# A change to a kernel

A Trainium2 kernel in raw Bass. Each change is traced through the code before it is run; then its result is given, and at the end why.

## The inputs

The reference program's inputs, by name, type and shape:

~~~text
x: float32 [1250, 512]
src: int32 [20000]
dst: int32 [20000]
edge_attr_8: float32 [20000, 8]
edge_type_2: int32 [20000]
edge_weight: float32 [20000]
L0_gnn_weight: float32 [512, 512]
L0_gnn_bias: float32 [512]
L1_gnn_basis1: float32 [30, 512, 512]
L1_gnn_att1: float32 [2, 30]
L1_gnn_gate_w1: float32 [2, 512, 1]
L1_gnn_root1: float32 [512, 512]
L1_gnn_bias1: float32 [512]
L1_gnn_basis2: float32 [30, 512, 512]
L1_gnn_att2: float32 [2, 30]
L1_gnn_gate_w2: float32 [2, 512, 1]
L1_gnn_root2: float32 [512, 512]
L1_gnn_bias2: float32 [512]
L2_gnn_W: float32 [512, 512]
L2_gnn_b: float32 [512]
L3_gnn_Wq: float32 [512, 512]
L3_gnn_bq: float32 [512]
L3_gnn_Wk: float32 [512, 512]
L3_gnn_bk: float32 [512]
L3_gnn_Wv: float32 [512, 512]
L3_gnn_bv: float32 [512]
L3_gnn_Wo: float32 [512, 512]
L3_gnn_bo: float32 [512]
~~~

## The kernel

This version passes the check below. Parts that the changes do not touch are left out, as marked.

~~~python
from contextlib import ExitStack
import concourse.bass as bass
from concourse import mybir
F32 = mybir.dt.float32
F16 = mybir.dt.float16
BF16 = mybir.dt.bfloat16
I32 = mybir.dt.int32
ALU = mybir.AluOpType
ACT = mybir.ActivationFunctionType
AX = mybir.AxisListType
P = 128
NODES = 1250
NT = -(-NODES // P)
NN = NT * P
D = 512
FT = D // P
EDGES = 20000
EC = 125
CH = EDGES // EC
# ... lines 20 to 26 left out
CW = 32
TT = NN // CW
MA = 4
MH = CW * MA
PIECES = [(0, 512), (512, 1024), (1024, NN)]
HOTS = 8
FIXED = 4
MORE = 2
BIG = 1e30
QUADS = 2
RB = 256
# ... lines 38 to 41 left out
REAL = [(0, 512), (512, 1024), (1024, NODES)]
MIXES = P // 4
BC = 8
GC = 2
# ... lines 46 to 54 left out
M0 = 8
def gnn_resnorm(nc, a, out):
    ctx = ExitStack()
    with ctx:
        def sb(name, shape, dt):
            return ctx.enter_context(nc.sbuf_tensor(name, shape, dt))
        def sem(name):
            return ctx.enter_context(nc.semaphore(name))
# ... lines 63 to 75 left out
        R3 = sb("R3", [P, RELS * FT * NN], F32)
        W = sb("W", [P, 3, FT, D], F32)
        ident = sb("ident", [P, P], F32)
        ident16 = sb("ident16", [P, P], F16)
        ones = sb("ones", [P, P], F32)
        ones16 = sb("ones16", [P, P], F16)
        b16 = sb("b16", [P, 2, D], F16)
        attbd = sb("attbd", [P, 2, RELS, FT], F32)
        stat = sb("stat", [P, 16], F32)
        gw16 = sb("gw16", [P, 2, 2, FT, RELS], F16)
        gate = sb("gate", [P, NT, RELS], F32)
        qkb = sb("qkb", [DK, 2, HEADS], F32)
        w_b = W[:, :, :, :].rearrange("p a b c -> p (a b c)")
# ... lines 89 to 91 left out
        r3 = R3[:, :]
        CT = R1[:, :].rearrange("p (r k n) -> p r k n", r=2, k=NT)
        A16 = r2.bitcast(F16).rearrange("p (q k n) -> p q k n", q=2, k=NT)
        own = XX[:, :].bitcast(F16).rearrange("p (c m w) -> p c m w", c=CH, m=MA)
        hot = r3[:, 0:HOTS * NN // 2].bitcast(F16).rearrange("p (s r) -> p s r", s=HOTS)
        stage16 = r3[:, HOTS * NN // 2:HOTS * NN // 2 + 4 * NN // 2].bitcast(F16).rearrange("p (s r) -> p s r", s=4)
        assert HOTS * NN // 2 == NT * D and NT * D + FT * D <= RELS * FT * NN
        o = 0
        def in_w(n):
            nonlocal o
# ... lines 102 to 117 stand in the diff
            o += n
            assert o <= NT * NN
            return r1f[:, o - n:o]
        src_i = tmp(CH).bitcast(I32)
        dst_i = tmp(CH).bitcast(I32)
        typ_i = tmp(CH).bitcast(I32)
        wgt = tmp(CH)
        dcm_i = tmp(2 * EC).bitcast(I32).rearrange("p (g e) -> p g e", g=2)
        dcm = tmp(2 * EC).rearrange("p (g e) -> p g e", g=2)
        ext = tmp(4)
        diag4 = tmp(4 * HALF).rearrange("p (q c) -> p q c", q=4)
        crow = tmp(4 * HALF)
        ramp = tmp(CH)
        inside = tmp(CH)
        cond = tmp(CH)
        val = tmp(CH)
        bound = tmp(2)
        lohi = tmp(2)
        tabi = tmp(3).bitcast(I32)
        upper = tmp(TT)
        attin = tmp(2 * RELS)
        jmask = tmp(FT)
        jp = tmp(2)
        jpi = tmp(2).bitcast(I32)
        visits = tmp(1)
        rowf = tmp(CH)
        parts_i = tmp(CH).bitcast(I32)
        parts = tmp(CH)
        part_col = tmp(CH)
# ... lines 147 to 152 stand in the diff
            "p (g h q n) -> p g h q n", g=2, q=2, h=2)
        XTP = r3[:, 0:NT * D].rearrange("p (k f n) -> p k f n", k=NT, f=FT)
        W0P = r3[:, NT * D:NT * D + FT * D].rearrange("p (f n) -> p f n", f=FT)
        o = 0
        eq = r2[:, o:o + CH * CW // 2].bitcast(F16).rearrange("p (c w) -> p c w", c=CH)
        o += CH * CW // 2
        valA = r2[:, o:o + CH * MA // 2].bitcast(F16).rearrange("p (c m) -> p c m", m=MA)
        o += CH * MA // 2
        brow = r2[:, o:o + 2 * D].rearrange("p (a n) -> p a n", a=2)
        assert o + 2 * D <= NT * NN - 16 * D
        XT16 = XX[:, NT * D:].bitcast(F16).rearrange("p (q f n) -> p q f n", q=2, f=FT)
        W16 = w_b.bitcast(F16).rearrange("p (s q f n) -> p s q f n", s=3, q=2, f=FT)
        SUP = r3[:, 0:NT * D].bitcast(F16).rearrange("p (q k f) -> p q k f", q=2, k=NT)
        Z = r3.bitcast(F16).rearrange("p (r q k f) -> p r q k f", r=RELS, q=2, k=NT)
        def four(region, at):
            return region[:, at:at + 4 * D].rearrange("p (t n) -> p t n", t=4)
# ... lines 169 to 175 stand in the diff
        def BASIS(m):
            return BASIS_FIRST[m % 4] if m < M0 else BASIS_1[m % 4] if m < MIXES else BASIS_2[m % 2]
        def WST(m):
            return (wst_first if m < M0 else wst_1 if m < MIXES else wst_2)[:, m // 2 % 2, :, :, :]
# ... lines 180 to 186 left out
        bhl = r2[:, o:o + BC * HEADS].bitcast(F16).rearrange("p (c m) -> p c m", c=BC)
        o += BC * HEADS
        bramp = r2[:, o:o + GC * EC // 2].bitcast(F16)
        BM = r2[:, 0:GC * BC * EC // 2].bitcast(F16).rearrange("p (c e) -> p c e", c=BC)
        BMW = r2[:, GC * BC * EC // 2:GC * BC * EC].bitcast(F16).rearrange("p (c e) -> p c e", c=BC)
# ... lines 192 to 217 left out
        first = kept(BC)
# ... lines 219 to 257 left out
        assert 6 * BW <= half
        NB = len(BR)
        Wo = W[:, 2, :, :]
        PS = ctx.enter_context(nc.psum_tensor("PS", [P, 8, 512], F32))
        def mm_out(b, n, m=P):
            return PS[0:m, b, 0:n]
# ... lines 264 to 274 left out
        own_made = sem("own_made")
        hot_made = sem("hot_made")
        more_made = sem("more_made")
        more_used = sem("more_used")
# ... lines 279 to 288 stand in the diff
        jmask_made = sem("jmask_made")
        attbd_made = sem("attbd_made")
        minus_made = sem("minus_made")
        x_in = sem("x_in")
# ... lines 293 to 303 left out
        wl_made = sem("wl_made")
# ... lines 305 to 387 left out
        def tile_ranges(eng, t4):
            ap = tab[:, bass.ds(t4 * 4, 4)]
            _, vals = nc.values_load_multi_w_load_instructions(ap, engines=(eng.engine,), min_val=0,
                                                                max_val=2 ** 31 - 1)
            ranges = []
            for p in vals:
                first = within((p >> 8) & 255, 0, CH - FIXED - 1)
                end = within(first + (p & 255) + FIXED, FIXED + 1, CH)
                ranges.append((first, end, eng.snap(p >> 16)))
            return ranges
        def flat(ap):
            return ap.rearrange("p a b -> p (a b)")
# ... lines 400 to 421 left out
        def mixes_of(i):
            return range(min(M0 + 3 * i, MIXES), min(M0 + 3 * i + 3, MIXES))
# ... lines 424 to 430 left out
        def _(sp):
# ... lines 432 to 442 left out
            for n, name in enumerate(BIASES):
                sp.dma_start(brow[32 * (n % 4):32 * (n % 4) + 2, n // 4, :],
                             a[name].rearrange("(u n) -> u n", u=1).broadcast_to([2, D])).then_inc(small_in, 16)
            def load_basis(m):
                layer, s = divmod(m, MIXES)
                landed = basis2_in[m % 2] if layer else basis_in[m % 4]
                sp.dma_start(BASIS(m).rearrange("p c n -> p (c n)"), a[f"basis{layer + 1}_s"][s]).then_inc(landed, 16)
            def mixed(m):
                ahead = 2 if m >= MIXES else 4
                if m % MIXES < MIXES - ahead:
                    sp.wait_ge(w_done, m + 1)
                    load_basis(m + ahead)
            sp.wait_ge(tab_out, 1)
            sp.dma_start(tab_d[0, :].rearrange("(t k) -> t k", k=1), tabi[0:TT, 0:1]).then_inc(tab_out, 16)
            sp.wait_ge(tab_out, 17)
            sp.dma_start(tab, tab_d).then_inc(tab_in, 16)
            for m in range(M0 - 4):
                mixed(m)
            for lo in (0, NT // 2):
                sp.wait_ge(sup_made, lo + NT // 2)
# ... lines 463 to 480 stand in the diff
                        sp.dma_start(W16[:, r, q, :, :],
                                     w_d[layer][FT * r:FT * (r + 1), :, q, :].rearrange("j p n -> p j n")).then_inc(
                                         w_in[layer], 16)
            def load_whole(n, name):
# ... lines 485 to 496 stand in the diff
            weights_in(0)
            sp.wait_ge(o_done, NT)
            load_whole(0, "root1")
            sp.dma_start(bdst_c[0:HALF, :, :], a["dst_c"].rearrange("(g c) e -> c g e", g=2)).then_inc(b_in, 16)
# ... lines 501 to 504 left out
            for m in range(2):
                load_basis(MIXES + m)
# ... lines 507 to 522 left out
            sp.wait_ge(w_stored, 64 * MIXES)
# ... lines 524 to 572 left out
        def _(pool):
# ... lines 574 to 578 left out
            pool.iota(jpi[:, 0:1], [[0, 1]], base=0, channel_multiplier=1).then_inc(const, 1)
            pool.memset(ident[:, :], 0.0).then_inc(const, 1)
            pool.memset(ident16[:, :], 0.0).then_inc(const, 1)
# ... lines 582 to 586 left out
            for m in (ident, ident16):
                pool.affine_select(out=m[:, :], in_=m[:, :], compare_op=ALU.not_equal, fill=1.0,
                                   base=0, pattern=[[-1, P]], channel_multiplier=1).then_inc(const, 1)
            pool.affine_select(out=upper, in_=upper, compare_op=ALU.is_ge, fill=0.0,
                               base=0, pattern=[[1, TT]], channel_multiplier=-1).then_inc(const, 1)
            pool.memset(zero, 0.0).then_inc(zero_made, 1)
            pool.wait_ge(zero_made, 1)
            def zeros(n):
                cells = bias_d[0:DUMP, :].rearrange("(n p s) h -> n p (s h)", n=ZF, p=P)
                if n < ZS:
                    pool.dma_start(cells[n].rearrange("p (a b) -> p a b", b=NN),
                                   zero.rearrange("p (u n) -> p u n", u=1).broadcast_to([P, 2, NN])).then_inc(
# ... lines 599 to 619 left out
            for b in range(BATCHES):
# ... lines 621 to 624 left out
                for c in range(b * BC, (b + 1) * BC):
                    if c and c % GC == 0:
                        pool.wait_ge(scattered, 16 * c)
                    pool.indirect_dma_start(bias_d, bass.IndirectOffsetOnAxis(ap=idx[0:EC, c:c + 1], axis=0),
                                            attr[0:EC, c, :], None, bounds_check=DUMP + GC * P - 1, oob_is_err=True,
                                            compute_op=ALU.add).then_inc(scattered, 16)
# ... lines 631 to 633 left out
        def _(dve):
            V = nc.vector
            chain = [0]
            def step(ins):
                chain[0] += 1
                ins.then_inc(vs, 1)
                dve.wait_ge(vs, chain[0])
# ... lines 641 to 646 stand in the diff
            V.memset(PS[:, 2, :], 0.0)
            V.memset(PS[:, 5, :], 0.0).then_inc(ps_zero, 1)
            dve.wait_ge(ends_in, 16)
            step(V.tensor_copy(dcm[0:HALF, :, :], dcm_i[0:HALF, :, :]))
            V.tensor_reduce(ext[0:HALF, 0:2], dcm[0:HALF, :, :], AX.X, ALU.min)
# ... lines 652 to 655 left out
            step(V.tensor_scalar(flat(base[0:EC, :, :]), iota16[0:EC, 0:TT], float(NN), None, ALU.mult))
            V.tensor_scalar(bound[0:TT, 0:1], pidx[0:TT, :], float(CW), None, ALU.mult)
            step(V.tensor_scalar(bound[0:TT, 1:2], pidx[0:TT, :], float(CW), float(CW - 1), ALU.mult, ALU.add))
            step(V.tensor_scalar(ramp[0:TT, :], iota16[0:TT, 0:CH], -1.0, float(CH), ALU.mult, ALU.add))
            dve.wait_ge(ext_t, 1)
            step(V.tensor_copy(crow[0:TT, :], mm_out(0, 4 * HALF, TT)))
            step(V.tensor_scalar(inside[0:TT, :], crow[0:TT, 0:CH], bound[0:TT, 1:2], None, ALU.is_le))
            step(V.scalar_tensor_tensor(cond[0:TT, :], crow[0:TT, CH:2 * CH], bound[0:TT, 0:1], inside[0:TT, :],
                                        ALU.is_ge, ALU.mult))
            step(V.tensor_tensor(val[0:TT, :], cond[0:TT, :], ramp[0:TT, :], ALU.mult))
            step(V.tensor_reduce(lohi[0:TT, 0:1], val[0:TT, :], AX.X, ALU.max))
# ... lines 667 to 672 left out
            V.scalar_tensor_tensor(visits[0:TT, :], lohi[0:TT, 1:2], -float(FIXED), lohi[0:TT, 0:1], ALU.add,
                                   ALU.subtract).then_inc(ready, 1)
# ... lines 675 to 691 left out
            step(V.tensor_tensor(valA[0:EC, :, 2], wgt[0:EC, :], valA[0:EC, :, 3], ALU.subtract))
            dve.wait_ge(ext_t, 2)
            step(V.tensor_tensor(bound[0:TT, 0:1], PS[0:TT, 3, 0:1], lohi[0:TT, 1:2], ALU.subtract))
            step(V.tensor_scalar(bound[0:TT, 0:1], bound[0:TT, 0:1], float(CH), None, ALU.add))
            V.tensor_copy(tabi[0:TT, 0:1], bound[0:TT, 0:1])
            V.tensor_copy(tabi[0:TT, 1:2], lohi[0:TT, 0:1])
            step(V.tensor_copy(tabi[0:TT, 2:3], visits[0:TT, :]))
            for k in range(2):
                step(V.tensor_scalar(tabi[0:TT, 0:1], tabi[0:TT, 0:1], 8, None, ALU.logical_shift_left))
                step(V.tensor_tensor(tabi[0:TT, 0:1], tabi[0:TT, 0:1], tabi[0:TT, k + 1:k + 2], ALU.bitwise_or))
            V.tensor_copy(inside[0:TT, 0:1], visits[0:TT, :]).then_inc(tab_out, 1)
            step(V.tensor_tensor(eq[0:EC, :, :],
                                 part_col[0:EC, :].rearrange("p (c u) -> p c u", u=1).broadcast_to([EC, CH, CW]),
                                 iota16[0:EC, 0:CW].rearrange("p (u w) -> p u w", u=1).broadcast_to([EC, CH, CW]),
                                 ALU.is_equal))
            V.tensor_copy(rowf[0:EC, 0:1], rowf[0:EC, 0:1]).then_inc(ready, 1)
            V.tensor_tensor(own[0:EC, 0:CH, :, :],
                            eq[0:EC, 0:CH, :].rearrange("p c (u w) -> p c u w", u=1).broadcast_to(
                                [EC, CH, MA, CW]),
                            valA[0:EC, 0:CH, :].rearrange("p c (m u) -> p c m u", u=1).broadcast_to(
# ... lines 712 to 753 stand in the diff
            step(V.tensor_reduce(lowrow, ident[:, :].rearrange("p (g u) -> p g u", u=32)[:, :, 1], AX.X, ALU.add))
# ... lines 755 to 772 stand in the diff
                                PS[:, 6 + i % 2, :].rearrange("p (a b) -> p a b", a=FT),
                                XT16[:, 0, :, i * P:(i + 1) * P], ALU.subtract).then_inc(xt_made, 1)
            def mixed_low(m):
                h = m % 2
                dve.wait_ge(wh_made, m + 1)
                V.tensor_tensor(WST(m)[:, h, 1, :], mm_out(MIXED(m), D), WST(m)[:, h, 0, :],
                                ALU.subtract).then_inc(wl_made, 1)
            def split_low(n):
                src, slot = SPLITS[n]
                dve.wait_ge(w16h_made, n + 1)
                V.tensor_tensor(W16[:, slot, 1, :, :], src, W16[:, slot, 0, :, :], ALU.subtract).then_inc(w16_made, 1)
            def norm(s, i):
                dve.wait_ge(o_done, s * NT + i + 1)
                z = mm_out(4 + i % 2, D)
                x = X[:, i, :]
                if s == 3:
                    V.scalar_tensor_tensor(x, z, dis[:, i:i + 1], x, ALU.mult, ALU.add).then_inc(o_used, 1)
                else:
                    V.tensor_tensor(x, z, x, ALU.add).then_inc(o_used, 1)
# ... lines 792 to 796 left out
                V.tensor_scalar(x, x, mv[:, 0:1], rstd, ALU.subtract, ALU.mult).then_inc(x_made, 1)
                dve.wait_ge(x_made, NORMS[s] * NT + i + 1)
            def z_low(s, k):
                for r in range(ZRELS[s]):
# ... lines 801 to 803 left out
                    V.scalar_tensor_tensor(Z[:, r, 1, k, :], mm_out(zi % 2, D), scale, Z[:, r, 0, k, :], ALU.mult,
                                           ALU.subtract).then_inc(zl_made, 1)
# ... lines 806 to 815 left out
            for k in range(1, NT):
                z_low(1, k)
                if k == 2:
# ... lines 819 to 821 left out
                    V.scalar_tensor_tensor(bdf[0:HALF, :, :], bdf[0:HALF, :, :], float(NN), bsf[0:HALF, :, :],
                                           ALU.mult, ALU.add).then_inc(keyc_made, 1)
                    V.tensor_copy(bkey[0:EC, :], bdst_t[0:EC, :])
                    step(V.tensor_copy(btf[0:EC, :], bsrc_t[0:EC, :]))
                    V.scalar_tensor_tensor(bkey[0:EC, :], bkey[0:EC, :], float(NN), btf[0:EC, :],
                                           ALU.mult, ALU.add).then_inc(bkey_made, 1)
# ... lines 828 to 840 left out
                if k == 7:
                    dve.wait_ge(bmb_done, 1)
                    V.tensor_tensor(attr[0:EC, :, :], attr[0:EC, :, :],
                                    PS[0:EC, 6, 0:HEADS].rearrange("p (u h) -> p u h", u=1).broadcast_to(
                                        [EC, CH, HEADS]), ALU.subtract).then_inc(bdiff_made, 1)
            def matched(b, lows=()):
# ... lines 847 to 851 left out
                four = [EC, BC // GC, GC, GC * EC]
# ... lines 853 to 868 left out
                V.scalar_tensor_tensor(bhl[0:EC, :, HEADS:], attr[0:EC, cs, :], BSCALE, bhl[0:EC, :, 0:HEADS],
                                       ALU.mult, ALU.subtract).then_inc(bhl_made, 1)
# ... lines 871 to 881 left out
            def summed_low(b):
                cs = slice(b * BC, (b + 1) * BC)
                dve.wait_ge(bsh_made, b + 1)
                V.tensor_tensor(attr[0:EC, cs, :],
                                PS[0:EC, 0, 0:16 * BC].rearrange("p (c m) -> p c m", c=BC)[:, :, HEADS:],
                                attr[0:EC, cs, :], ALU.add).then_inc(bsl_made, 1)
# ... lines 888 to 900 left out
            def summed_counts(i):
# ... lines 902 to 905 left out
                V.tensor_tensor(blk, blk, ident16[:, :], ALU.add).then_inc(csum_made, 1)
# ... lines 907 to 916 left out
            V.tensor_copy(degs, PS[:, 3, 32:32 + NT]).then_inc(deg_copied, 1)
# ... lines 918 to 927 left out
            V.tensor_scalar(negative, ident16[0:DK, 0:DK], -1.0, None, ALU.mult).then_inc(negative_made, 1)
            for i in range(NT):
                norm(3, i)
                blk = CT[:, 0, i, i * P:(i + 1) * P]
                V.tensor_tensor(blk, blk, ident16[:, :], ALU.subtract).then_inc(loops_out, 1)
# ... lines 933 to 938 left out
            def neighbours(i):
                dve.wait_ge(mt_done, i + 1)
                V.tensor_scalar(nmask[:, i, 0:NODES], TURNED(i)[:, 0:NODES], 0.0, -BIG, ALU.is_equal, ALU.mult).then_inc(
# ... lines 942 to 954 left out
            def max_turned(q):
                dve.wait_ge(mxt_done, q + 1)
                V.tensor_scalar(mxT[0:NT * 4, q, :], mm_out(BANK_OF("m", q), P, NT * 4), -1.0 / MSCALE, None, ALU.mult).then_inc(
# ... lines 958 to 986 left out
            def inverted(rb, q, half):
                lo, hi = half * RB // 2, min((half + 1) * RB // 2, width(rb))
                dve.wait_ge(den_read, rb + 1)
                V.reciprocal(rden[:, q, lo:hi], rden[:, q, lo:hi]).then_inc(rden_made, 1)
# ... lines 991 to 998 left out
            def residual(i):
                dve.wait_ge(p_done, i + 1)
                V.tensor_tensor(X[:, i, :], mm_out(7, D), X[:, i, :], ALU.add).then_inc(r_made, 1)
# ... lines 1002 to 1032 left out
        def _(act):
            S = nc.scalar
            for i in range(2):
                act.dma_start(attin[0:BJ, RELS * i:RELS * (i + 1)], a[f"att{i + 1}_r"]).then_inc(att_in, 16)
            for i in range(2):
                lo, hi = i * NT // 2, (i + 1) * NT // 2
                act.dma_start(XTP[:, lo:hi, :, :].rearrange("p k f n -> p (k f n)"),
                              a["xt"][:, lo * D:hi * D]).then_inc(xtp_in[i], 16)
# ... lines 1041 to 1044 left out
            for j in range(4):
                act.sem_inc(stored[j], 48)
            act.sem_inc(evicted, 2)
# ... lines 1048 to 1053 left out
            def mix_stored(g):
                layer, s = 2 * g // MIXES, 2 * g % MIXES
                act.wait_ge(wl_made, 2 * g + 2)
                for c in range(4):
                    dst = w_d[layer].rearrange("j (s c) q n -> c j s q n", c=4)
                    act.dma_start(dst[c, :, s:s + 2, :, :],
                                  WST(2 * g)[32 * c:32 * c + RELS * FT, :, :, :]).then_inc(w_stored, 16)
            def first_high(i):
                act.wait_ge(sup_done, i + 1)
                S.activation(SUPS[:, 0, i, :], mm_out(6 + i % 2, D), ACT.Copy).then_inc(suph_made, 1)
            def first_low(i):
                act.wait_ge(sup_less, i + 1)
                S.activation(SUPS[:, 1, i, :], mm_out(6 + i % 2, D), ACT.Copy).then_inc(sup_made, 1)
            def first_mix_high(m):
# ... lines 1068 to 1070 left out
                S.activation(WST(m)[:, m % 2, 0, :], mm_out(MIXED(m), D), ACT.Copy).then_inc(wh_made, 1)
            def first_mix_low(m):
                act.wait_ge(w_less, m + 1)
                S.activation(WST(m)[:, m % 2, 1, :], mm_out(MIXED(m), D), ACT.Copy).then_inc(wl_made, 1)
                if m % 2:
                    mix_stored(m // 2)
            for i in range(NT + 1):
# ... lines 1078 to 1080 left out
                    first_low(i - 1)
                if i >= 2:
                    if i - 2 < M0:
                        first_mix_high(i - 2)
                    if i >= 3:
# ... lines 1086 to 1116 stand in the diff
                             PS[:, 6 + i % 2, :].rearrange("p (a b) -> p a b", a=FT), ACT.Copy).then_inc(xth_made, 1)
            def mixed_high(m):
                g, h = m // 2, m % 2
                if h == 0 and m % MIXES >= 4:
                    act.wait_ge(w_stored, 64 * (g - 1))
                act.wait_ge(w_done, m + 1)
                S.activation(WST(m)[:, h, 0, :], mm_out(MIXED(m), D), ACT.Copy).then_inc(wh_made, 1)
                if h == 0 and m % MIXES and m != M0:
                    mix_stored(g - 1)
            def split_high(n):
# ... lines 1127 to 1130 left out
                elif n in (2, 3):
                    act.wait_ge(zz_done, Z0[3])
                elif n == 4:
                    act.wait_ge(o_done, 3 * NT)
                elif n == 5:
                    act.wait_ge(zz_done, Z0[3] + NT)
                S.activation(W16[:, slot, 0, :, :], src, ACT.Copy).then_inc(w16h_made, 1)
            def deviation(s, i):
                act.wait_ge(var_made, NORMS[s] * NT + i + 1)
                S.activation(std, mv[:, 1:2], ACT.Sqrt, bias=eps).then_inc(std_made, 1)
            def gates_opened(layer, lo, hi):
                act.wait_ge(gate_done, layer * NT + hi)
                if layer:
                    act.wait_ge(zl_made, Z0[2])
                S.activation(gate[:, lo:hi, :].rearrange("p a b -> p (a b)"), PS[:, 3, RELS * lo:RELS * hi],
                             ACT.Sigmoid).then_inc(gate_made, 1)
                act.wait_ge(gate_made, 2 * layer + 1 + (lo > 0))
            def z_high(s, k):
                for r in range(ZRELS[s]):
                    zi = Z0[s] + k * ZRELS[s] + r
                    act.wait_ge(zz_done, zi + 1)
                    scale = dis[:, k:k + 1] if s == 3 else gate[:, k, r:r + 1]
                    S.activation(Z[:, r, 0, k, :], mm_out(zi % 2, D), ACT.Copy, scale=scale).then_inc(zh_made, 1)
            for i in range(NT):
                for m in mixes_of(i):
# ... lines 1156 to 1163 stand in the diff
            transposed(1, NT - 1)
            z_high(1, 1)
            gates_opened(0, ZBATCH, NT)
            for k in range(2, NT):
# ... lines 1168 to 1170 left out
                if k == 7:
                    act.wait_ge(bdiff_made, 1)
                    S.activation(attr[0:EC, :, :], attr[0:EC, :, :], ACT.Exp).then_inc(bexp_made, 1)
            def hidden(i):
# ... lines 1175 to 1177 left out
                S.activation(HT, mm_out(4 + i % 2, D), ACT.Relu).then_inc(h_made, 1)
            def summed_high(b):
                act.wait_ge(bsum_done, b + 1)
                S.activation(attr[0:EC, b * BC:(b + 1) * BC, :],
                             PS[0:EC, 0, 0:16 * BC].rearrange("p (c m) -> p c m", c=BC)[:, :, 0:HEADS],
                             ACT.Copy).then_inc(bsh_made, 1)
# ... lines 1184 to 1211 left out
            S.activation(dis, degs, ACT.Sqrt).then_inc(dis_sqrt, 1)
# ... lines 1213 to 1227 left out
            def high_part(g):
                o_, which, p_ = g // 6, g // 3 % 2, g % 3
                lo, hi = PIECES[p_]
# ... lines 1231 to 1237 left out
            def low_part(g):
                o_, which, p_ = g // 6, g // 3 % 2, g % 3
                lo, hi = PIECES[p_]
# ... lines 1241 to 1247 left out
            def value(i):
                act.wait_ge(v_done, i + 1)
                S.activation(VA[:, i, :, :].rearrange("p h e -> p (h e)"), mm_out(BANK_OF("v", i), D),
                             ACT.Copy).then_inc(v_made, 1)
# ... lines 1252 to 1270 left out
            def y_kept(rb, q):
# ... lines 1272 to 1274 left out
                S.activation(yT[:, 2 * q:2 * q + 2, rb * RB:rb * RB + w],
                             PS[:, 4 + q, :].rearrange("p (e r) -> p e r", e=2)[:, :, 0:w], ACT.Copy).then_inc(y_read, 1)
# ... lines 1277 to 1289 left out
            def deviations(k, lo, hi):
                act.wait_ge(stats_made, hi)
                S.activation(rstds[:, lo:hi], mvs[:, lo:hi, 1], ACT.Sqrt, bias=eps).then_inc(std4_made, 1)
# ... lines 1293 to 1295 left out
        def _(pe):
            T = nc.tensor
# ... lines 1298 to 1301 left out
            def mix(m):
                layer = m // MIXES
                if layer:
                    pe.wait_ge(basis2_in[m % 2], 16 * ((m - MIXES) // 2 + 1))
                else:
                    pe.wait_ge(basis_in[m % 4], 16 * (m // 4 + 1))
                if m >= 2:
                    pe.wait_ge(wl_made, m - 1)
# ... lines 1310 to 1314 left out
            def first_mix_less(m):
                pe.wait_ge(wh_made, m + 1)
                T.matmul(mm_out(MIXED(m), D), minus16[:, :], WST(m)[:, m % 2, 0, :], start=False, stop=True,
                         skip_group_check=True).then_inc(w_less, 1)
# ... lines 1319 to 1326 left out
            def first_less(i):
                pe.wait_ge(suph_made, i + 1)
                T.matmul(mm_out(6 + i % 2, D), minus16[:, :], SUPS[:, 0, i, :], start=False, stop=True,
                         skip_group_check=True).then_inc(sup_less, 1)
            pe.wait_ge(w0_in, 16)
            pe.wait_ge(minus_made, 1)
            for i in range(NT + 1):
                if i < NT:
                    first_support(i)
                if i == 1:
                    pe.wait_ge(ready, 2)
                    T.matmul(mm_out(3, 1, TT), upper[0:TT, :], visits[0:TT, :], start=True, stop=True).then_inc(ext_t, 1)
# ... lines 1339 to 1343 left out
                if i >= 2:
                    if i - 2 < M0:
                        mix(i - 2)
                    if i >= 3:
                        first_mix_less(i - 3)
            pe.wait_ge(wl_made, M0)
# ... lines 1350 to 1359 stand in the diff
                    return ins
                def fixed(m):
                    pe.wait_ge(hot_made, t4 * 16 + (FIXED * j + m + 1))
                    return visit(lo + m, lambda p0, p1: hot[0:EC, FIXED * (j % 2) + m, p0:p1], m == 0)
                pe.wait_ge(evicted, t4 * 4 + (j + 1))
                fixed(0)
                with pe.Fori(lo + FIXED, hi) as c:
                    v = c + off
# ... lines 1368 to 1382 stand in the diff
                else:
                    pe.wait_ge(x_made, {1: 0, 3: 1, 4: 2}[n] * NT + i + 1)
                if (n - 1) * NT + i >= 2:
                    pe.wait_ge(xt_made, (n - 1) * NT + i - 1)
                for f in range(FT):
                    src = HT[:, f * P:(f + 1) * P] if n == 2 else X[:, i, f * P:(f + 1) * P]
                    ins = T.transpose(PS[:, 6 + i % 2, f * P:(f + 1) * P], src, ident[:, :])
                ins.then_inc(xt_done, 1)
            def gates(layer, i):
# ... lines 1392 to 1396 left out
                for n, (p, q) in enumerate(THREE):
                    for f in range(FT):
                        ins = T.matmul(PS[:, 3, RELS * i:RELS * (i + 1)], XT16[:, p, f, i * P:(i + 1) * P],
# ... lines 1400 to 1415 left out
            def out_tile(s, i, mixes=()):
# ... lines 1417 to 1424 left out
                if s == 0:
                    terms = [(A16[:, p, k, rows], SUP[:, q, k, :]) for p, q in THREE for k in range(NT)]
                    terms.append((one, bias))
                elif s == 3:
                    terms = [(CT[:, 0, k, rows], Z[:, 0, q, k, :]) for k in range(NT) for q in range(2)]
                else:
                    terms = [(XT16[:, p, f, rows], W16[:, 2, q, f, :]) for p, q in THREE for f in range(FT)]
                    terms.append((one, bias))
                    terms += [(CT[:, r, k, rows], Z[:, r, q, k, :]) for k in range(NT) for r in range(RELS)
                              for q in range(2)]
                every = len(terms) // (len(mixes) + 1)
                for n, (lhs, rhs) in enumerate(terms):
                    ins = T.matmul(mm_out(4 + i % 2, D), lhs, rhs, start=n == 0, stop=n == len(terms) - 1)
                    if mixes and n % every == every - 1 and n < len(terms) - 1:
                        mix(mixes.pop(0))
# ... lines 1440 to 1446 stand in the diff
                out_tile(0, i, mixes_of(i))
                if i >= 2:
                    turn(1, i - 2)
                if i >= 3:
# ... lines 1451 to 1459 left out
            for k in range(2, NT):
                z_tile(1, k)
                if k == 4:
                    pe.wait_ge(bmax_made, 1)
                    T.transpose(mm_out(7, EC, HEADS), bmax[0:EC, :], ident[0:EC, 0:EC]).then_inc(bmt_done, 1)
# ... lines 1465 to 1544 left out
            def queries_keys(g):
                o_, which, p_ = g // 6, g // 3 % 2, g % 3
                lo, hi = PIECES[p_]
# ... lines 1548 to 1553 left out
            def less_high(g):
                o_, which, p_ = g // 6, g // 3 % 2, g % 3
                lo, hi = PIECES[p_]
                pe.wait_ge(qkh_made, g + 1)
                for e in range(2):
                    ins = T.matmul(PS[DK * e:DK * (e + 1), BANK_OF("q", g), 0:hi - lo], negative,
                                   (QHH, KHL)[which][0:DK, 2 * o_ + e, lo:hi], start=False, stop=True,
                                   skip_group_check=True)
                ins.then_inc(ql_done, 1)
            def values(i):
# ... lines 1564 to 1570 left out
                T.matmul(mm_out(bank, D), one, bias, start=False, stop=True).then_inc(v_done, 1)
# ... lines 1572 to 1585 left out
            def max_turned(q):
                turn_free("m", q)
                pe.wait_ge(mxk_made, q + 1)
                T.transpose(mm_out(BANK_OF("m", q), P, NT * 4), mxk[:, q, :], ident[:, :]).then_inc(mxt_done, 1)
# ... lines 1590 to 1662 left out
            def projected(i):
# ... lines 1664 to 1669 left out
                T.matmul(mm_out(7, D), one, bias, start=False, stop=True).then_inc(p_done, 1)
# ... lines 1671 to 1731 left out
~~~

## The check

Each version is built for the chip and then run in the instruction-level simulator with its race detector on. The run must end, and the outputs must be finite and agree with the reference within bounds. A version can fail by a data race, a semaphore race, a deadlock, NaN or inf, wrong values, a read of memory that it has not written, or a refusal by the build. The simulator fills memory that was never written with NaN and refuses most reads of bytes that still belong to an earlier tile. The race detector takes semaphore waits and drains, with what follows from them, as order. Queue order serves between TensorE's matmuls and transposes, except in the row-tile case below; on another engine it does not order a compute instruction's write after an earlier compute instruction's read, whatever the distance. It also counts as data races, when nothing orders them, two engines on one PSUM bank and 32-partition quadrant, reads included; two matmuls from different row tiles of one tiling mode into one bank and quadrant; and two Pool instructions in which different Q7 cores both read or both write the same 16 partitions, the cores being counted from each operand's start partition. A wait on an engine's compute instruction covers its earlier compute instructions. Most reads of SBUF or PSUM bytes last written under another tensor's name are refused, padding included.

## Change 1, to the kernel above

~~~diff
--- before.py
+++ after.py
@@ -102,16 +102,14 @@
             o += n
             assert o <= 3 * FT * D
             return w_b[:, o - n:o]
-        ah = [in_w(NN) for b in range(2)]
-        al = [in_w(NN // 2).bitcast(F16) for b in range(2)]
-        key = in_w(CH)
+        o = 8 * D
         base = in_w(TT).rearrange("p (t u) -> p t u", u=4)
         iota16 = in_w(NN // 2).bitcast(F16)
         tab = in_w(TT)[0:1, :].bitcast(I32)
-        assert o >= 2 * FT * D
-        zero = in_w(NN)
+        fix16 = in_w(P // 2).bitcast(F16)
+        zero = r3[:, NT * D + 2 * NN + CH:NT * D + 3 * NN + CH]
         more = zero.bitcast(F16).rearrange("p (s r) -> p s r", s=MORE)
-        minus16 = in_w(P // 2).bitcast(F16)
+        key = r3[:, NT * D + 2 * NN:NT * D + 2 * NN + CH]
         o = 0
         def tmp(n):
             nonlocal o
@@ -147,6 +145,7 @@
         over = tmp(CH)
         gw = tmp(2 * FT * RELS).rearrange("p (i f r) -> p i f r", i=2, f=FT)
         lowrow = tmp(1)
+        minus16 = tmp(P // 2).bitcast(F16)
         assert o <= 6 * NN // 2 + NN // 4
         SUPS = r1f[:, NT * NN - NT * D:NT * NN].bitcast(F16).rearrange("p (q k f) -> p q k f", q=2, k=NT)
         wst_first = r1f[:, NT * NN // 2 - 4 * D:NT * NN // 2].bitcast(F16).rearrange(
@@ -169,7 +168,7 @@
         def staged(region, at):
             return region[:, at:at + 4 * D].bitcast(F16).rearrange("p (g h q n) -> p g h q n", g=2, q=2, h=2)
         BASIS_FIRST = [four(r2, NT * NN - (4 - n) * 4 * D) for n in range(4)]
-        BASIS_1 = [four(r3, NT * D), four(r3, NT * D + 4 * D), four(w_b, 0), four(w_b, 4 * D)]
+        BASIS_1 = [four(w_b, 0), four(w_b, 4 * D), four(r3, NT * D), four(r3, NT * D + 4 * D)]
         BASIS_2 = [four(r2, 8 * D), four(r2, 12 * D)]
         wst_1 = staged(w_b, 8 * D)
         wst_2 = staged(r2, 16 * D)
@@ -279,10 +278,10 @@
         built = sem("built")
         evicted = sem("evicted")
         stored = [sem(f"stored{j}") for j in range(4)]
-        a_built = sem("a_built")
-        asum_made = sem("asum_made")
-        a0h_made = sem("a0h_made")
-        a0_made = sem("a0_made")
+        copied = sem("copied")
+        fixed_up = sem("fixed_up")
+        fix_made = sem("fix_made")
+        pad_zero = sem("pad_zero")
         ends_in = sem("ends_in")
         att_in = sem("att_in")
         small_in = sem("small_in")
@@ -463,18 +462,19 @@
                 sp.dma_start(sup_d[:, :, lo:lo + NT // 2, :], SUPS[:, :, lo:lo + NT // 2, :]).then_inc(sup_out, 16)
             for t in range(TT):
                 k, j = divmod(t, 4)
-                if j == 0 and k >= 2:
-                    sp.wait_ge(a0_made, k - 1)
                 if t == 8:
                     sp.wait_ge(sup_out, 32)
                     sp.wait_ge(b16_made, 1)
                 if t == 24:
                     sp.wait_ge(w_stored, 64 * M0 // 2)
-                sp.wait_ge(evicted, t + 3)
+                if t == 32:
+                    for m in range(M0, M0 + 2):
+                        load_basis(m)
+                sp.wait_ge(copied, t + 1)
+                sp.dma_start(A16[32 * j:32 * j + 32, 0, k, :], stage16[96:128, j, :]).then_inc(stored[j], 16)
                 for r in range(RELS):
-                    sp.dma_start(CT[32 * j:32 * j + 32, r, k, :], stage16[32 * r:32 * r + 32, j, 0:NN]).then_inc(
+                    sp.dma_start(CT[32 * j:32 * j + 32, r, k, :], stage16[32 * r:32 * r + 32, j, :]).then_inc(
                         stored[j], 16)
-                sp.dma_start(al[k % 2][32 * j:32 * j + 32, :], stage16[64:96, j, 0:NN]).then_inc(stored[j], 16)
             def weights_in(layer):
                 for r in range(RELS):
                     for q in range(2):
@@ -485,12 +485,9 @@
                 sp.dma_start(SPLITS[n][0].rearrange("p t n -> p (t n)"), a[name]).then_inc(late_in[n], 16)
             for j in range(4):
                 sp.wait_ge(stored[j], 48 * (NT + 1))
-            for m in range(M0, M0 + 2):
+            for m in range(M0 + 2, M0 + 4):
                 load_basis(m)
             sp.dma_start(X.rearrange("p k f -> p (k f)"), a["x"]).then_inc(x_in, 16)
-            sp.wait_ge(a0_made, NT)
-            for m in range(M0 + 2, M0 + 4):
-                load_basis(m)
             for m in range(M0, MIXES):
                 mixed(m)
             sp.wait_ge(w_stored, 64 * MIXES // 2)
@@ -641,6 +638,8 @@
             dve.sem_inc(more_made, CH)
             dve.wait_ge(const, CONST)
             V.tensor_scalar(minus16, ident16[:, :], -1.0, None, ALU.mult).then_inc(minus_made, 1)
+            V.memset(fix16[:, 0:96], 0.0)
+            V.tensor_tensor(fix16[:, 96:128], ident16[:, 64:96], ident16[:, 96:128], ALU.subtract).then_inc(fix_made, 1)
             step(V.tensor_scalar(jpi[:, 1:2], jpi[:, 0:1], FT - 1, None, ALU.bitwise_and))
             step(V.tensor_copy(jp[:, 0:1], jpi[:, 1:2]))
             V.tensor_scalar(jmask, iota16[:, 0:FT], jp[:, 0:1], None, ALU.is_equal).then_inc(jmask_made, 1)
@@ -712,42 +711,31 @@
                                 [EC, CH, MA, CW]), ALU.mult).then_inc(own_made, 1)
             dve.wait_ge(zero_out, 16 * ZS)
             dve.wait_ge(sup_done, NT)
+            dve.wait_ge(wl_made, M0)
+            V.memset(PS[:, 2, NODES - 2 * D:NN - 2 * D], 0.0)
+            V.memset(PS[:, 5, NODES - 2 * D:NN - 2 * D], 0.0).then_inc(pad_zero, 1)
             dve.wait_ge(tab_in, 16)
             def make(rng, t4, j):
                 lo, hi, off = rng
                 def fixed(m):
-                    V.tensor_scalar(hot[0:EC, FIXED * (j % 2) + m, :], iota16[0:EC, :], base[0:EC, bass.ds(t4, 1), j],
+                    V.tensor_scalar(hot[0:EC, FIXED * (j % 2) + m, 0:NODES], iota16[0:EC, 0:NODES], base[0:EC, bass.ds(t4, 1), j],
                                     key[0:EC, bass.ds(lo + m, 1)], ALU.add, ALU.is_equal).then_inc(hot_made, 1)
                 dve.wait_ge(built, t4 * 4 + (j + 1))
                 fixed(0)
                 with dve.Fori(lo + FIXED, hi) as c:
                     v = c + off
                     dve.wait_ge(more_used, v + 1)
-                    V.tensor_scalar(flat(more[0:EC, bass.ds(v & (MORE - 1), 1), :]), iota16[0:EC, :],
+                    V.tensor_scalar(flat(more[0:EC, bass.ds(v & (MORE - 1), 1), 0:NODES]), iota16[0:EC, 0:NODES],
                                     base[0:EC, bass.ds(t4, 1), j], key[0:EC, bass.ds(c, 1)], ALU.add,
                                     ALU.is_equal).then_inc(more_made, 1)
                 for m in range(1, FIXED):
                     fixed(m)
-            def asum(k, b):
+            def windows(t4):
+                rngs = tile_ranges(dve, t4)
                 for j in range(4):
-                    dve.wait_ge(stored[j], (k + 2) * 48)
-                V.tensor_tensor(ah[b], ah[b], al[b], ALU.add).then_inc(asum_made, 1)
-            def a0_low(k, b):
-                dve.wait_ge(a0h_made, k + 1)
-                V.tensor_tensor(flat(A16[:, 1, bass.ds(k, 1), :]), ah[b], flat(A16[:, 0, bass.ds(k, 1), :]),
-                                ALU.subtract).then_inc(a0_made, 1)
-            def windows(t4, lag, b):
-                rngs = tile_ranges(dve, t4)
-                make(rngs[0], t4, 0)
-                if lag > 1:
-                    a0_low(t4 - 2, b)
-                make(rngs[1], t4, 1)
-                make(rngs[2], t4, 2)
-                make(rngs[3], t4, 3)
-                if lag > 0:
-                    asum(t4 - 1, 1 - b)
+                    make(rngs[j], t4, j)
             with dve.Fori(0, 1) as t4:
-                windows(t4, 0, 0)
+                windows(t4)
             dve.wait_ge(small_in, 16 * SMALL_LOADS)
             step(V.tensor_copy(gw16[:, 0, :, :, :], gw))
             V.tensor_tensor(gw16[:, 1, :, :, :], gw, gw16[:, 0, :, :, :], ALU.subtract)
@@ -755,18 +743,8 @@
             step(V.tensor_scalar(lowrow, lowrow, -1.0, None, ALU.mult))
             step(V.tensor_copy(b16[:, :, :], brow))
             V.scalar_tensor_tensor(b16[:, :, :], b16[:, :, :], lowrow, brow, ALU.mult, ALU.add).then_inc(b16_made, 1)
-            with dve.Fori(1, 2) as t4:
-                windows(t4, 1, 1)
-            with dve.Fori(1, NT // 2) as t:
-                for e in range(2):
-                    windows(t * 2 + e, 2, e)
-            dve.wait_ge(a0h_made, NT - 1)
-            V.tensor_tensor(A16[:, 1, NT - 2, :], ah[0], A16[:, 0, NT - 2, :], ALU.subtract).then_inc(a0_made, 1)
-            for j in range(4):
-                dve.wait_ge(stored[j], 48 * (NT + 1))
-            V.tensor_tensor(ah[1], ah[1], al[1], ALU.add).then_inc(asum_made, 1)
-            dve.wait_ge(a0h_made, NT)
-            V.tensor_tensor(A16[:, 1, NT - 1, :], ah[1], A16[:, 0, NT - 1, :], ALU.subtract).then_inc(a0_made, 1)
+            with dve.Fori(1, NT) as t4:
+                windows(t4)
             def turned_low(n, i):
                 dve.wait_ge(xth_made, (n - 1) * NT + i + 1)
                 V.tensor_tensor(XT16[:, 1, :, i * P:(i + 1) * P],
@@ -1086,31 +1064,19 @@
                         first_mix_low(i - 3)
             assert M0 == NT - 2
             act.wait_ge(tab_in, 16)
-            def a0_high(k, b):
-                act.wait_ge(asum_made, k + 1)
-                S.activation(flat(A16[:, 0, bass.ds(k, 1), :]), ah[b], ACT.Copy).then_inc(a0h_made, 1)
-            def group(t4, b=None, again=True):
+            act.wait_ge(pad_zero, 1)
+            with act.Fori(0, NT) as t4:
                 for j in range(4):
                     act.wait_ge(built, t4 * 4 + (j + 3))
                     act.wait_ge(stored[j], t4 * 48 + 48)
-                    if j == 0 and again:
-                        act.wait_ge(a0_made, t4 - 1)
                     banks = PS[:, 3 * (j % 2):3 * (j % 2) + 3, :].rearrange("p a b -> p (a b)")
-                    S.activation(stage16[0:96, j, 0:NN], banks[0:96, 0:NN], ACT.Copy)
-                    S.activation(ah[0 if b is None else 1 - b][32 * j:32 * j + 32, :], banks[96:128, 0:NN],
+                    S.activation(stage16[:, j, :], banks[:, 0:NN], ACT.Copy).then_inc(copied, 1)
+                    act.wait_ge(fixed_up, t4 * 4 + (j + 1))
+                    S.activation(flat(A16[32 * j:32 * j + 32, 1, bass.ds(t4, 1), :]), banks[96:128, 0:NN],
                                  ACT.Copy).then_inc(evicted, 1)
-                    if j == 2 and b is not None:
-                        a0_high(t4 - 1, b)
-            group(0, None, False)
-            group(1, 0, False)
-            with act.Fori(1, NT // 2) as t:
-                for e in range(2):
-                    group(t * 2 + e, 1 - e)
             act.wait_ge(sup_out, 32)
             for q in range(2):
                 act.dma_start(SUP[:, q, :, :], sup_d[:, q, :, :]).then_inc(sup_in[q], 16)
-            act.wait_ge(asum_made, NT)
-            S.activation(A16[:, 0, NT - 1, :], ah[1], ACT.Copy).then_inc(a0h_made, 1)
             def transposed(n, i):
                 act.wait_ge(xt_done, (n - 1) * NT + i + 1)
                 S.activation(XT16[:, 0, :, i * P:(i + 1) * P],
@@ -1156,8 +1122,9 @@
                     mixed_high(m)
                 if i >= 2:
                     transposed(1, i - 2)
+                if MIXES - 1 in mixes_of(i):
+                    mix_stored(MIXES // 2 - 1)
                 deviation(0, i)
-            mix_stored(MIXES // 2 - 1)
             transposed(1, NT - 2)
             gates_opened(0, 0, ZBATCH)
             z_high(1, 0)
@@ -1350,10 +1317,16 @@
             pe.sem_inc(more_used, CH + MORE)
             pe.sem_inc(built, 2)
             pe.wait_ge(tab_in, 16)
-            def build(rng, j, t4):
+            def fix(t4, j):
+                pe.wait_ge(copied, t4 * 4 + (j + 1))
+                for b, (p0, p1) in enumerate(REAL):
+                    ins = T.matmul(mm_out(3 * (j % 2) + b, p1 - p0), fix16[:, :], stage16[:, j, p0:p1], start=False,
+                                   stop=True, skip_group_check=True)
+                ins.then_inc(fixed_up, 1)
+            def build(rng, j, t4, first):
                 lo, hi, off = rng
                 def visit(c, hots, first):
-                    for b, (p0, p1) in enumerate(PIECES):
+                    for b, (p0, p1) in enumerate(REAL):
                         ins = T.matmul(mm_out(3 * (j % 2) + b, p1 - p0),
                                        own[0:EC, bass.ds(c, 1), :, :].rearrange("p c m w -> p (c m w)"),
                                        hots(p0, p1), start=first, stop=True, skip_group_check=True)
@@ -1368,15 +1341,21 @@
                     pe.wait_ge(more_made, v + 1)
                     visit(c, lambda p0, p1: flat(more[0:EC, bass.ds(v & (MORE - 1), 1), p0:p1]),
                           False).then_inc(more_used, 1)
+                if j:
+                    fix(t4, j - 1)
+                elif not first:
+                    fix(t4 - 1, 3)
                 for m in range(1, FIXED):
                     ins = fixed(m)
                 ins.then_inc(built, 1)
             pe.wait_ge(own_made, 1)
-            with pe.Fori(0, NT) as t4:
-                rngs = tile_ranges(pe, t4)
-                for j in range(4):
-                    build(rngs[j], j, t4)
-            pe.sem_inc(a_built, 1)
+            pe.wait_ge(fix_made, 1)
+            for lo, hi in ((0, 1), (1, NT)):
+                with pe.Fori(lo, hi) as t4:
+                    rngs = tile_ranges(pe, t4)
+                    for j in range(4):
+                        build(rngs[j], j, t4, lo == 0)
+            fix(NT - 1, 3)
             def turn(n, i):
                 if n == 2:
                     pe.wait_ge(h_made, i + 1)
@@ -1440,7 +1419,8 @@
                 ins.then_inc(o_done, 1)
             pe.wait_ge(evicted, TT + 2)
             pe.wait_ge(b16_made, 1)
-            pe.wait_ge(a0_made, NT)
+            for j in range(4):
+                pe.wait_ge(stored[j], 48 * (NT + 1))
             pe.wait_ge(sup_in[0], 16)
             pe.wait_ge(sup_in[1], 16)
             for i in range(NT):
~~~

### Trace

1. The diff, hunk by hunk.
 - Aliases: `ah` and `al` go. `base`, `iota16`, `tab` and a new `fix16` sit in `w_b` from 8*D. `key` and `zero`/`more` move into `r3`.
 - `minus16` moves into the `tmp` area.
 - `BASIS_1` is reordered: `w_b` halves first, `r3` halves last.
 - Semaphores `a_built`, `asum_made`, `a0h_made`, `a0_made` become `copied`, `fixed_up`, `fix_made`, `pad_zero`.
 - SP stores wait on `copied`; the A16 high rows come from `stage16[96:128]`; bases 8 and 9 load at t = 32, bases 10 and 11 after the `stored` waits.
 - DVE makes `fix16`, zeroes pads in banks 2 and 5, makes hots of NODES columns, and drops `asum` and `a0_low`.
 - ACT copies all 128 rows to `stage16`, then evicts rows 96:128 into `A16[:, 1]`.
 - `mix_stored(MIXES // 2 - 1)` moves into the loop.
 - PE gains `fix` and uses REAL pieces; its later wait becomes `stored`.

2. Space and overlap. With NT=10, NN=1280, D=512, CH=160, in fp32 words: `base` 4096..4136, `iota16` to 4776, `tab` to 4816, `fix16` to 4880, under the asserted 6144. In `r3` (the CT and `stored` counts give RELS 2, so 10240 words): `hot` 0..5120, `stage16` 5120..7680, `key` 7680..7840, `zero` 7840..9120. W0P covers 5120..7168, so neither key nor zero meets it. Nothing collides inside the build phase.

3. `minus16` in `tmp`. Summing the printed `tmp` calls with HALF=80 gives about 3365 words, below 4160. CT block k=5 covers words 3200..3840 and would overwrite it from t=20; the printed readers are `first_less` and `first_mix_less`, which PE issues before the builds. A store at t=20 follows `copied`, hence `built`, hence those matmuls. Closed.

4. Arithmetic of the fix. `fix16[:, 96:128]` is `ident16[:, 64:96] - ident16[:, 96:128]`, so matmul row 96+i adds stage16[64+i] − stage16[96+i]. PSUM then holds H + L16 − H16, and H16 was stored to `A16[:, 0]`. The two halves sum to H + L16, as intended; rows 0..95 receive zero. `start=False` adds because the tile's visits set the bits on the same REAL columns.

5. Pads. ACT reads 1280 columns, PE writes 1250, so bank 2 or 5 columns 226..255 must be finite. DVE clears them after `wl_made >= M0`; ACT waits `pad_zero`, and PE's first matmul waits `hot_made`, a later DVE instruction. Bank order holds.

6. Can the loop hang? Take linear tile t. PE `fixed(0)` needs `evicted >= t+1`; with 2 seeded, that is tile t−2 evicted. That eviction needs `fixed_up` t−1, issued within build(t−1). The fix for t−1 within build(t) waits `copied >= t`; ACT's copy of t−1 waits `built >= t+2`, which the seed and t finished builds give. For t4=0, j=0 `first` skips the fix; t4=1, j=0 runs fix(0,3) waiting for 4. Last: `fix(NT - 1, 3)` runs after the loops and waits `copied >= 40`. DVE waits `built` for tile t−2. No cycle appears.

7. Slot reuse of `stage16` inside the loop. Tile t+4 rewrites slot j after ACT itself waited `fixed_up` for tile t and `stored[j] >= t4*48+48`. Three DMAs of 16 per tile give 48, with 48 seeded; both readers of the slot are covered.

8. A16 and `eq`. The k=0 store lands on words 0..640, where `eq` lay; `eq` is last read for `own`, and PE waits `own_made` before building. `brow` at 2880..3904 is reached only from t=16, after the `b16_made` wait at t=8. `A16[:, 1]` reuses BASIS_FIRST words after all M0 mixes. Closed.

9. Bases 8 and 9. Words 0..4096 of `w_b` no longer hold anything printed, and at t=32 SP has passed `w_stored` at t=24, so the earlier uses of `basis_in[0]` and `[1]` are over.

10. Bases 10 and 11. `BASIS(10)` is `four(r3, NT * D)`, words 5120..7168; `BASIS(11)` is words 7168..9216. SP issues both after `sp.wait_ge(stored[j], 48 * (NT + 1))`. Who still reads these words? `key` and `more` readers finished: the last `copied` follows the last `built`, which follows all visits. The store DMAs finished through `stored`. There is now a third reader: PE's `fix` with `stage16[:, j, p0:p1]`. For slots 0, 1, 2 of the last group, the fix lies in build(j+1) ahead of that build's `built` increment, so it is covered.

11. Slot 3 of tile 39 is different. Its reader is the trailing `fix(NT - 1, 3)`, which waits only `copied >= 40` and signals `fixed_up`. Slot 3 is words 5120+3*640 = 7040..7680, and REAL columns read 7040..7665. Base 10 writes 7040..7168 of that and base 11 writes 7168 upward, on all partitions. Does SP wait for that matmul? Its line is `sp.wait_ge(copied, t + 1)` where the old line waited `evicted`; `stored[3]` rises only by ACT's seed and by DMAs issued after `copied`. Neither chain contains the last `fixed_up` or the last `evicted`. The printed SP lines from the loop to `load_basis(m)` hold no wait that covers that matmul.

12. Can timing order it? The stores take about 2 µs by the Trainium skill's DMA page, so the matmuls would usually finish first, and values could come out right. That is no ordering for a detector that counts semaphore waits: the DMA write and the PE read both hang from `copied` = 40 with nothing between them.

13. Remaining places. SUP overwrites `hot` after ACT's own last `fixed_up` wait. X over `own` follows `built`, and the fix does not read `own`. `wst_1` covers `fix16`, but ACT writes it after `w_done`, which PE signals past the trailing fix. The moved `mix_stored` keeps its `wl_made` wait; the DVE loop order is left out.

14. Forecast: the unordered pair of step 11 exists on every schedule, and no earlier fault was found. The run is expected to be reported as a data race on R3 between the trailing fix matmul and the basis loads.

Verdict before the run: it fails with a data race (chance of passing: 6 in 100).

### Result

The version failed with a data race.

~~~text
RaceCondition: Single-core race (core 0)
WRITE(R3) without proper synchronization with prior op READ(R3) which is PE instruction #822, but this WRITE is only synchronized with PE instructions through #821. The current op is SDMA packets on HWDGE queue of SP (qSPDynamicHW) engines 0,1,2,3,4,5,6,7,8,9,10,11,12,13,14,15 (#145 on engine 0).
Prior Instruction I-6348 :  PE Matmult wait:S[copied]>=40 out=[dt.float32@PS_set+1536:[[4096, 128], [1, 512]]] in=[dt.float16@R3_set+14080:[[20480, 128], [1, 512]], dt.float16@W_set+9632:[[12288, 128], [1, 128]]] start_tensor_calc=False stop_tensor_calc=True tile_size=(128, 128) tile_position=(0, 0) 
Current Instruction I-253 :  SP DMACopy wait:S[stored3]>=528 out=[dt.float32@R3_set+5120:[[10240, 128], [1, 2048]]] in=[dt.float32@in_basis1_s_set+2621440:[[2048, 128], [1, 2048]]] queue=qSPDynamicHW mode=Copy oob_is_err=True cce_op=AluOpType.bypass single_packet=False ant_dge_precooked=True  update:S[basis_in2]+=16
~~~

## Trying a fix

Step 11 holds the fault. PE #822 is in the trailing `fix(NT - 1, 3)` after `copied>=40`; the SP write at R3+5120 is base 10, ordered only through #821. SP must wait for all 40 `fixed_up` increments before bases 10 and 11.

~~~diff
--- before.py
+++ after.py
@@ -486,4 +486,5 @@
             for j in range(4):
                 sp.wait_ge(stored[j], 48 * (NT + 1))
+            sp.wait_ge(fixed_up, TT)
             for m in range(M0 + 2, M0 + 4):
                 load_basis(m)
~~~

Each of the 40 fixes increments `fixed_up` once, on its last matmul, so TT orders both basis loads after every fix read. The last fix needs `copied` = 40, which SP has already passed, so the wait adds no cycle. No buffer moves. The remaining risk is a fault hidden behind this race, such as the moved `mix_stored` against the left-out DVE loop or a left-out reader of the moved regions; the printed waits suggest neither. Chance of passing: 87 in 100.

The patched version passed the check.

The pass confirms that one wait orders both basis loads after the trailing fix, and shows no second fault; the version was not run on a chip. The patch cures the fault. Both bases need the wait, since the last fix reads words that each of them writes. The `x` load, which SP issues behind them, now starts after the last fix too, though that fix reads nothing in `own`. "SP must wait for all 40 `fixed_up` increments": `evicted >= TT + 2` would also serve, since ACT's last eviction waits `fixed_up`.

## Why change 1 failed

The deciding rule is the check's: only semaphore waits and drains, with what follows from them, order accesses on two engines. The Trainium skill's architecture page also calls unsynchronised access to the same memory a real hazard. Before the change the `stored` waits sufficed, because only SP's stores read `stage16`.

The trace in hindsight. Step 11 decided it and holds: it named the slot, its late reader and the missing wait before the run.

The result settles the RELS 2 inferred in step 2, since R3 has 10240 words per partition, and the place of `fix16` at word 4816 (fp16 element 9632). The pass of the patched version shows that the check raises nothing else, including the deadlock question of step 6. Step 3's total rested on HALF=80, whose definition is left out, and step 13 left the DVE loop order open. Step 12's remark on timing was not tested, since no version was run on a chip.

To carry over. When a change adds a reader on another engine to a staging buffer, check that the wait guarding the buffer's next overwrite covers that reader too, above all for the last trip, whose read falls after the loop's final increment.
